# A change to a kernel

A Trainium2 kernel in raw Bass. Each change is traced through the code before it is run; then its result is given, and at the end why.

## The inputs

From the reference program:

~~~python
kernel_name = 'mk_xattn_ffn_d1_seqx_r4_0f6130'
~~~

The reference program's inputs, by name, type and shape:

~~~text
x: float32 [64, 128, 256]
ctx_768: float32 [64, 128, 192]
mask_BxS2_bk0: bool [64, 128]
L0_xattn_ln_x_g: float32 [192]
L0_xattn_ln_x_b: float32 [192]
L0_xattn_ln_l_g: float32 [256]
L0_xattn_ln_l_b: float32 [256]
L0_xattn_qn_g: float32 [64]
L0_xattn_kn_g: float32 [64]
L0_xattn_Wq: float32 [256, 256]
L0_xattn_Wkv: float32 [512, 192]
L0_xattn_Wlkv: float32 [512, 256]
L0_xattn_Wo: float32 [256, 256]
L0_xattn_bo: float32 [256]
L0_ffn_router_weight: float32 [32, 256]
L0_ffn_router_bias: float32 [32]
L0_ffn_gate_w: float32 [32, 128, 256]
L0_ffn_up_w: float32 [32, 128, 256]
L0_ffn_down_w: float32 [32, 256, 128]
L0_ffn_shared_gate_w: float32 [256, 256]
L0_ffn_shared_up_w: float32 [256, 256]
L0_ffn_shared_down_w: float32 [256, 256]
~~~

## The kernel

This version passes the check below. Parts that the changes do not touch are left out, as marked.

~~~python
import concourse.bass as bass
from concourse import mybir
from contextlib import ExitStack
P = 128
NB, D, DC = 64, 256, 192
H, DH = 4, 64
E, I, TOPK, NG = 32, 128, 4, 4
UNITS = NB // 2
T = NB * P
ROW = D + 2
TILES = (T * TOPK + E * (P - 1)) // P
SLOTS = 8
# ... lines 13 to 15 left out
KC = DC - P
LN_EPS, RMS_EPS = 1e-5, 1e-8
SCALE, ROUTE_SCALE = DH ** -0.5, 2.5
# ... lines 19 to 21 left out
class Unit:
    def __init__(self, i, par):
        self.i, self.par = i, par
        self.n = 2 * i + par
    def __add__(self, d):
        q, r = divmod(self.par + d, 2)
        return Unit(self.i + q, r)
    def exists(self):
        return 0 <= self.n < UNITS
def ge(eng, sem, value):
    if value > 0:
        eng.wait_ge(sem, value)
def upto(value, cap):
    return min(value, cap)
def at(start, n):
    return slice(start, start + n) if isinstance(start, int) else bass.ds(start, n)
def in_order(step, n):
    for s in range(n):
        step(Unit(s // 2, s % 2))
RSQRT_STEPS = 8
# ... lines 42 to 48 stand in the diff
IN_ARENA = 4
ER_DEPTH = 4
def build(nc, x, ctx, mask, ln_x_g, ln_x_b, ln_l_g, ln_l_b, qn_g, kn_g, wq, wkv, wlkv, wo, bo,
          rw, rb, gate, up, down, sgate, sup, sdown, out):
    fp32, bf16, i32, u8 = mybir.dt.float32, mybir.dt.bfloat16, mybir.dt.int32, mybir.dt.uint8
    ALU, ACT, AX = mybir.AluOpType, mybir.ActivationFunctionType, mybir.AxisListType.X
    lists = nc.dram_tensor("lists", [TILES * P, ROW], fp32).ap()
    expert_out = nc.dram_tensor("expert_out", [T * TOPK, D], fp32).ap()
    with ExitStack() as c:
        def sb(name, shape, dt=fp32):
            return c.enter_context(nc.sbuf_tensor(name, shape, dt))
        def pb(name, shape):
# ... lines 61 to 63 left out
        x1 = sb("x1", [P, NB, D])
        mr = sb("mr", [P, NB, 2])
        ident = sb("ident", [P, P])
        w_sg = sb("w_sg", [P, 2, 2 * P])
        w_su = sb("w_su", [P, 2, 2 * P])
        w_sd = sb("w_sd", [P, 2, D])
        arena = sb("arena", [P, E * 3 * D])
        used = [0]
        def part(*shape):
            n = 1
            for s in shape:
                n *= s
            v = arena[:, used[0]:used[0] + n]
            used[0] += n
            if len(shape) == 1:
                return v
            names = "abcd"[:len(shape)]
# ... lines 81 to 93 stand in the diff
        kT = part(4, 2, 2 * P)
        probs = part(2, H, 2 * P)
        probsT = part(2, 2, H * P)
        oT = part(D)
        vv = part(4 * 2, H, DH)
        spare = used[0]
        pay_mid = part(2, TOPK, ROW)
        late = 2 * E + 2 * 2 * P + 2 * TOPK * E + 2 * TOPK * ROW
        assert used[0] <= E * 3 * D - late, (used[0], E * 3 * D - late)
        used[0] = E * 3 * D - late
        w_r = part(2, E)
        n1T = part(2, 2 * P)
        wj = part(2, TOPK, E)
        pay_last = part(2, TOPK, ROW)
        early = E - -(-late // D)
        w_gu = arena[:, 0:E * 2 * D].rearrange("p (e k n) -> p e k n", e=E, k=2)
        w_dn = arena[:, E * 2 * D:E * 3 * D].rearrange("p (e n) -> p e n", e=E)
        pay = sb("pay", [P, 4, TOPK, ROW])
        mask_u8 = sb("mask_u8", [1, 4, 2, P], u8)
        mask_row = sb("mask_row", [1, 2, 2, 2, 2 * P], bf16)
        ones_row = sb("ones_row", [1, P], bf16)
# ... lines 115 to 121 stand in the diff
        stats = sb("stats", [P, 6, 6])
        mv = sb("mv", [P, 6, 2])
        va, ra, nb = sb("va", [P, 30]), sb("ra", [P, 30]), sb("nb", [P, 6])
        ry, rt = sb("ry", [P, 30]), sb("rt", [P, 30])
        nmax = sb("nmax", [P, 2, H])
        den, rden = sb("den", [P, 2, H]), sb("rden", [P, 2, H])
        esc = sb("esc", [P, 2, E])
        sc = sb("sc", [P, 2, E])
        sfc = sb("sfc", [P, 2, E])
        g8 = sb("g8", [P, 2, NG, 8])
        gs = sb("gs", [P, 2, 10])
        gr = sb("gr", [P, 2, 10])
# ... lines 134 to 141 left out
        before = sb("before", [P, 2, E], bf16)
# ... lines 143 to 152 left out
        history = sb("history", [P, UNITS, E])
# ... lines 154 to 164 left out
        hist_j = sb("hist_j", [P, UNITS * E], bf16)
# ... lines 166 to 168 left out
        ps = [pb(f"ps{n}", [P, 512]) for n in range(5)]
# ... lines 170 to 178 left out
        t_x, t_c, t_k, t_q, t_n = sem("t_x"), sem("t_c"), sem("t_k"), sem("t_q"), sem("t_n")
        e_x, e_c, e_k, e_q, e_n = sem("e_x"), sem("e_c"), sem("e_k"), sem("e_q"), sem("e_n")
        pa_full, pb_full, pc_full = sem("pa_full"), sem("pb_full"), sem("pc_full")
        pa_free, pb_free, pc_free = sem("pa_free"), sem("pb_free"), sem("pc_free")
        sq_full, ss_done, scaled = sem("sq_full"), sem("ss_done"), [sem("scaled0"), sem("scaled1")]
# ... lines 184 to 188 left out
        y_full, y_done = sem("y_full"), sem("y_done")
        pay_x, lg_full, lg_exp = sem("pay_x"), sem("lg_full"), sem("lg_exp")
# ... lines 191 to 198 left out
        ranks_read = sem("ranks_read")
# ... lines 200 to 205 left out
        rows = pay.rearrange("p a k n -> p (a k) n")
        xs = [rows[:, n, :] for n in range(SLOTS)]
        yy = [rows[:, SLOTS + n, 0:D] for n in range(SLOTS)]
# ... lines 209 to 228 left out
        def scaling(j):
            heads = raw[:, j, :].rearrange("p (g d) -> p g d", d=DH)
            return (heads, heads,
                    ra[:, 6 + 12 * j:18 + 12 * j].rearrange("p (g o) -> p g o", o=1).to_broadcast([P, 12, DH]))
        def paid(u):
            if u.n == UNITS - 1:
                return pay_last
            return pay_mid if u.n % 3 == 1 else pay[:, 0:2] if u.n % 3 == 0 else pay[:, 2:4]
        def slots(u):
            return slot[:, 3 if u.n == UNITS - 1 else u.n % 3]
# ... lines 239 to 253 left out
        def col(v, a, b):
            return v[a:b].rearrange("(p o) -> p o", o=1)
# ... lines 256 to 259 left out
        esum, e2 = part(2, D), part(2, 2, D)
        res = part(2, 2, D)
        late_set = [part(2 * D) for _ in range(4)]
# ... lines 263 to 274 left out
        @block.sync
        def _(sp):
            def load(u):
                ge(sp, hats, u.n - 1)
                ge(sp, mask_ready, u.n - 3)
                sp.dma_start(x1[:, at(2 * u.n, 2), :],
                             x[at(2 * u.n, 2)].rearrange("j p n -> p j n")).then_inc(loaded[u.par], 16)
                sp.dma_start(c_in[:, u.par], ctx[at(2 * u.n, 2)].rearrange("j p n -> p j n"))\
                  .then_inc(loaded[u.par], 16)
                sp.dma_start(mask_u8[0:1, u.n % 4], mask[0:1, at(2 * u.n, 2), :])\
                  .then_inc(loaded[u.par], 16)
            load(Unit(0, 0))
# ... lines 287 to 299 stand in the diff
            ):
                sp.dma_start(dst, src).then_inc(consts, 16)
            load(Unit(0, 1))
            for dst, src in ((w_sg, sgate), (w_su, sup), (w_sd, sdown)):
                sp.dma_start(dst[:, :, :], src.rearrange("(k p) n -> p k n", p=P)).then_inc(shared_in, 16)
            def blank_pages(at_page, n, signal):
                for m in range(0, n, FILL):
                    sp.dma_start(lists[at((at_page + m) * P, FILL * P), :].rearrange("(p k) n -> p k n", p=P),
                                 pad[:, :, :]).then_inc(signal, 16)
            def blank_unit(u):
                ge(sp, blank[u.par], BLANK_UNIT * u.i)
                blank_pages(2 * TOPK * u.n + E, 2 * TOPK, blank[u.par])
# ... lines 312 to 317 left out
            def step(s):
                if (s + 3).exists():
                    load(s + 3)
                if s.exists():
                    blank_unit(s)
                if (s + -2).exists() and s.exists():
# ... lines 324 to 327 left out
            in_order(step, UNITS + 2)
            sp.wait_ge(y_done, NB)
# ... lines 330 to 334 left out
            for b in range(3):
                sp.wait_ge(scat[b], scattered(b, UNITS))
            for par in range(2):
                sp.wait_ge(blank[par], BLANK_UNIT * UNITS // 2)
            sp.wait_ge(rows_ready, UNITS)
# ... lines 340 to 360 left out
            for v in range(UNITS):
                if v + ER_DEPTH < UNITS:
                    load_er(v + ER_DEPTH)
                store(v)
            for m in stored:
                sp.wait_ge(m, 16 * UNITS // 2)
        @block.gpsimd
        def _(pool):
            pool.memset(ident[:, :], 0.0).then_inc(q3, 1)
# ... lines 370 to 388 left out
            pool.affine_select(out=ident[:, :], in_=ident[:, :], compare_op=ALU.not_equal, fill=1.0,
# ... lines 390 to 410 left out
            def scatter(u):
                ge(pool, placed, u.n + 1)
                if (u + 2).exists():
                    pool.wait_ge(spread[u.par], 32 * (u.i + 1))
                ge(pool, rows_ready, u.n + 1)
                if u.n == 0:
                    pool.wait_ge(blank_start, 16 * E // FILL)
                ge(pool, blank[u.par], BLANK_UNIT * (u.i + 1))
                paced = (u + 4).exists()
                for j in range(2):
                    for k in range(TOPK):
                        if paced and (j, k) == (0, 2):
                            pool.wait_ge(pb_full, 2 * u.n + 10)
                        if paced and (j, k) == (0, 3):
                            pool.wait_ge(s_full, 2 * u.n + 8)
# ... lines 426 to 436 stand in the diff
            def step(s):
                a, r = s + 1, s + -3
                if a.exists():
                    add_bias(a)
                    mask_bias(a)
                if r.exists():
                    places(r)
                    scatter(r)
            mask_bias(Unit(0, 0))
            pool.wait_ge(consts, 16 * CONSTS)
            add_bias(Unit(0, 0))
            in_order(step, UNITS + 3)
# ... lines 449 to 455 left out
                scatter_tile(t, t % SLOTS)
        @block.tensor
        def _(pe):
            pe.wait_ge(consts, 16 * CONSTS)
            pe.wait_ge(made, MADE)
            def turn_inputs(u):
                pe.wait_ge(xhat, u.n + 1)
                ge(pe, e_k, 2 * u.n)
                for j in range(2):
                    for k in range(2):
                        m = pe.transpose(ps[0][:, k * D + j * P:k * D + (j + 1) * P],
                                         x_hat[:, j, k * P:(k + 1) * P], ident[:, :])
# ... lines 468 to 485 stand in the diff
                b = 2 * u.n + j
                pe.wait_ge(e_x, u.n + 1)
                tok = slice(j * P, (j + 1) * P)
                if j == 0:
# ... lines 490 to 507 stand in the diff
                tok = slice(j * P, (j + 1) * P)
# ... lines 509 to 515 stand in the diff
            def turn_k(u, j):
# ... lines 517 to 526 stand in the diff
                m.then_inc(t_k, 1)
            def turn_q(u):
                pe.wait_ge(e_k, 2 * u.n + 1)
                for k in range(2):
                    for j in range(2):
                        m = pe.transpose(ps[1][:, k * D + j * P:k * D + (j + 1) * P],
                                         raw[:, j, k * P:(k + 1) * P], ident[:, :])
                m.then_inc(t_q, 1)
            def scores(u, j):
                b = 2 * u.n + j
                pe.wait_ge(mask_ready, u.n + 1)
                pe.wait_ge(e_q, u.n + 1)
                pe.wait_ge(e_k, b + 1)
# ... lines 540 to 542 left out
                for ch in range(2):
                    for r in range(2):
                        rows = slice(r * DH, (r + 1) * DH)
                        m = pe.matmul(psS[:, r, ch], qT[rows, u.par, ch, j, :],
                                      kT[rows, 2 * u.par + j, ch, :], start=False, stop=ch == 1)
                m.then_inc(s_full, 1)
            def turn_probs(u, j):
                b = 2 * u.n + j
                pe.wait_ge(exp_done, b + 1)
                for key in range(2):
                    for g in range(H):
                        m = pe.transpose(psS[:, key].rearrange("p a n -> p (a n)")[:, g * P:(g + 1) * P],
                                         probs[:, j, g, key * P:(key + 1) * P], ident[:, :])
                m.then_inc(pt_full, 1)
            def mix_values(u, j):
                b = 2 * u.n + j
                pe.wait_ge(pt_ev, b + 1)
                pe.wait_ge(pc_free, b + 1)
                ge(pe, ot_ev, b)
                for ch in range(2):
                    for key in range(2):
                        for r in range(2):
                            g, h = 2 * r + ch, 2 * ch + r
                            m = pe.matmul(psO[r * DH:(r + 1) * DH, ch * P:(ch + 1) * P],
                                          vv[:, 4 * u.par + 2 * j + key, h, :], probsT[:, j, key, g * P:(g + 1) * P],
                                          start=key == 0, stop=key == 1)
                m.then_inc(pv_full, 1)
            def out_proj(u, j):
# ... lines 571 to 586 stand in the diff
                pe.wait_ge(ch_done, u.n + 1)
                pe.wait_ge(lg_exp, upto(u.n + 1, UNITS))
                pe.wait_ge(pc_free, upto(2 * u.n + 8, NB))
                pe.wait_ge(before_done, u.n + 1)
                for j in range(2):
                    o = ps[4][:, D + (2 + j) * E:D + (3 + j) * E]
                    pe.matmul(o, tri[:, :], chosen[:, u.par, j, :], start=True, stop=False)
                    if j == 1:
                        pe.matmul(o, ones_sq[:, :], chosen[:, u.par, 0, :], start=False, stop=False)
                    pe.matmul(o, ones_sq[:, :], before[:, u.par, :], start=False, stop=True)
                pe.matmul(ps[4][:, D + 4 * E:D + 5 * E], ones_sq[:, :], before[:, 1 - u.par, :],
                          start=True, stop=True).then_inc(pos_full, 1)
            def step(s):
                a, cc, r = s + 1, s + -2, s + -3
                scores(s, 0)
                if r.exists():
# ... lines 603 to 619 stand in the diff
                if a.exists():
                    turn_k(a, 0)
                turn_probs(s, 1)
# ... lines 623 to 638 stand in the diff
            turn_inputs(Unit(0, 1))
            in_order(step, UNITS)
            dbank = [psS[:, 0].rearrange("p a n -> p (a n)"), psS[:, 1].rearrange("p a n -> p (a n)")]
            def shared_turn(u):
                pe.wait_ge(nh, u + 1)
                ge(pe, nt_ev, u)
                for j in range(2):
                    for k in range(2):
                        m = pe.transpose(psO[:, k * D + j * P:k * D + (j + 1) * P],
                                         n1_of(u)[:, j, k * P:(k + 1) * P], ident[:, :])
                m.then_inc(nt_full, 1)
            def shared_up(u, mm):
                pe.wait_ge(nt_ev, u + 1)
                if u == 0:
                    pe.wait_ge(y_done, NB - 1 + mm)
# ... lines 654 to 667 left out
            def table_as_row():
                pe.wait_ge(table_made, 1)
                for q in range(NPT):
                    m = pe.matmul(ps[4][0:1, q * P:(q + 1) * P], tab_f[:, q:q + 1], ident[:, :], start=True, stop=True)
                m.then_inc(table_row, 1)
            last = Unit(UNITS // 2 - 1, 1)
# ... lines 674 to 699 left out
            pe.wait_ge(rows_ready, UNITS)
# ... lines 701 to 704 left out
            def turn_x(t, n):
                pe.wait_ge(xs_in[n], arrived(t))
                ge(pe, xst_ev, t - 1)
                for k in range(2):
                    m = pe.transpose(ps[n % 2][:, k * P:(k + 1) * P], xs[n][:, k * P:(k + 1) * P], ident[:, :])
# ... lines 710 to 746 left out
            for u in range(EARLY, UNITS + 1):
                if u < UNITS:
                    shared_up(u, 0)
                if u + 1 < UNITS:
                    shared_turn(u + 1)
                if u < UNITS:
# ... lines 753 to 756 left out
        def _(act):
            act.wait_ge(made, MADE)
            def normalise_x(u):
                act.wait_ge(dN, N_LINKS * (u.n + 1))
                ge(act, t_x, u.n)
                for j in range(2):
                    a = act.activation(x_hat[:, j, :], x1[:, at(2 * u.n + j, 1), :].rearrange("p a n -> p (a n)"),
                                       ACT.Identity, bias=nb[:, j:j + 1], scale=ra[:, j:j + 1])
                a.then_inc(xhat, 1)
            def normalise_c(u):
                ge(act, t_c, u.n)
                for j in range(2):
                    a = act.activation(c_hat[:, j, :], c_in[:, u.par, j, :],
                                       ACT.Identity, bias=nb[:, 2 + j:3 + j], scale=ra[:, 2 + j:3 + j])
                a.then_inc(hats, 1)
            def rows_to_scatter(u, j):
                if j == 0:
                    act.wait_ge(dN, N_LINKS * (u.n + 5))
                    if u.n != UNITS - 1:
                        ge(act, scat[u.n % 3], scattered(u.n % 3, u.n))
                many = 1 if (u + 2).exists() else TOPK
                act.activation(paid(u)[:, j, 0:many, 0:D], x1[:, at(2 * u.n + j, 1), :].to_broadcast([P, many, D]),
                               ACT.Identity, bias=nb[:, 4 + j:5 + j], scale=ra[:, 4 + j:5 + j]).then_inc(pay_x, 1)
            def inputs(u):
                act.wait_ge(t_x, u.n + 1)
                ge(act, pc_full, 2 * u.n)
                for k in range(2):
                    a = act.activation(lnT[:, k, :], ps[0][:, k * D:(k + 1) * D], ACT.Identity,
# ... lines 785 to 808 stand in the diff
                act.activation(vv[:, 4 * u.par + 2 * j + 1, :, 0:DH],
                               ps[4][:, 0:D].rearrange("p (h d) -> p h d", d=DH), ACT.Copy).then_inc(pc_free, 1)
            def exps(u, j):
                b = 2 * u.n + j
                act.wait_ge(m_done, b + 1)
                ge(act, pt_full, b - 1)
                for g in range(H):
                    a = act.activation(probs[:, j, g, :], psS[:, g // 2, g % 2], ACT.Exp,
                                       bias=nmax[:, j, g:g + 1], accum_out=den[:, j, g:g + 1])
                a.then_inc(den_done, 1)
            def weigh_probs(u, j):
                b = 2 * u.n + j
                act.wait_ge(rden_done, b + 1)
                for g in range(H):
                    a = act.activation(probs[:, j, g, :], probs[:, j, g, :], ACT.Copy, scale=rden[:, j, g:g + 1])
                a.then_inc(exp_done, 1)
            def probs_copy(u, j):
                b = 2 * u.n + j
                act.wait_ge(pt_full, b + 1)
                ge(act, pv_full, b - 1)
                for key in range(2):
                    a = act.activation(probsT[:, j, key, :], psS[:, key].rearrange("p a n -> p (a n)"), ACT.Copy)
                a.then_inc(pt_ev, 1)
            def o_copy(u, j):
                b = 2 * u.n + j
                act.wait_ge(pv_full, b + 1)
                ge(act, y_full, b)
                act.activation(oT, psO[:, 0:D], ACT.Copy).then_inc(ot_ev, 1)
# ... lines 837 to 847 stand in the diff
                ge(act, s_full, 2 * (u.n - 2) + j + 1)
                act.activation(kT[:, 2 * u.par + j].rearrange("p k n -> p (k n)"), ps[1 - j][:, :], ACT.Copy)\
                   .then_inc(e_k, 1)
            def q_copy(u):
                act.wait_ge(t_q, u.n + 1)
                act.activation(qT[:, u.par].rearrange("p k j n -> p (k j n)"), ps[1][:, :], ACT.Copy,
                               scale=gqk[:, 0:1]).then_inc(e_q, 1)
            def step(s):
                a, cc = s + 1, s + -2
# ... lines 857 to 876 stand in the diff
                exps(s, 1)
                o_copy(s, 0)
                weigh_probs(s, 1)
                if cc.exists():
                    logit_exp(cc)
                if a.exists():
                    k_copy(a, 0)
                probs_copy(s, 1)
                if a.exists():
                    k_copy(a, 1)
                    q_copy(a)
                    values_copy(a, 1)
                else:
                    rows_to_scatter(s + -1, 0)
                    rows_to_scatter(s + -1, 1)
                o_copy(s, 1)
                if (s + 2).exists():
                    inputs(s + 2)
            normalise_x(Unit(0, 0))
# ... lines 896 to 905 stand in the diff
            k_copy(Unit(0, 0), 1)
            act.wait_ge(gains, 2)
            q_copy(Unit(0, 0))
            inputs(Unit(0, 1))
            in_order(step, UNITS)
            def norm_again(u):
                ge(act, nt_full, u)
                for j in range(2):
                    b = 2 * u + j
                    a = act.activation(n1_of(u)[:, j, :], x1[:, b, :], ACT.Identity,
                                       bias=mr[:, b, 0:1], scale=mr[:, b, 1:2])
                a.then_inc(nh, 1)
            def turned(u):
                act.wait_ge(nt_full, u + 1)
                ge(act, sgu_full, 2 * u)
                act.activation(shared_set(u)[1], psO[:, :], ACT.Copy).then_inc(nt_ev, 1)
# ... lines 922 to 925 left out
            last = Unit(UNITS // 2 - 1, 1)
            act.wait_ge(scat[1], scattered(1, UNITS - 1))
            norm_again(0)
            turned(0)
            for u in range(EARLY):
                if u + 1 < EARLY:
                    if u + 1 == IN_ARENA:
                        act.wait_ge(scat[2], scattered(2, UNITS))
# ... lines 934 to 936 left out
                if u == 1:
                    act.wait_ge(blank_start, 16 * E // FILL)
                    for par in range(2):
                        act.wait_ge(blank[par], BLANK_UNIT * UNITS // 2)
# ... lines 941 to 955 left out
            def rows_copy(t, n):
                act.wait_ge(xst_full, t + 1)
                ge(act, gu_full, t - 1)
                act.activation(xsT[:, n % 2, :], ps[n % 2][:, 0:D], ACT.Copy).then_inc(xst_ev, 1)
            def weights_copy(t, n, e):
                ge(act, gu_full, t - 1)
                act.activation(w_now[n % 2], w_gu[:, at(e, 1)].rearrange("p a k n -> p (a k) n"), ACT.Copy)\
# ... lines 963 to 988 left out
            for u in range(EARLY, UNITS):
                if u + 1 < UNITS:
                    norm_again(u + 1)
                shared_silu(u, 0)
                if u + 1 < UNITS:
# ... lines 994 to 996 left out
        def _(dve):
# ... lines 998 to 1005 left out
            def parts_of(run):
                return run.exists(), (run + -4).exists()
            def input_statistics(run):
                ge(dve, loaded[run.par], 48 * (run.i + 1))
                for j in range(2):
                    dve.bn_stats(stats[:, j, :], x1[:, at(2 * run.n + j, 1), :].rearrange("p a n -> p (a n)"))
                    m = dve.bn_stats(stats[:, 2 + j, :], c_in[:, run.par, j, :])
                m.then_inc(dI, 1)
            def x1_statistics(run):
                link, n = chain(dN, N_LINKS, run)
                new, old = parts_of(run)
                if old:
                    u = run + -4
                    ge(dve, y_done, 2 * u.n + 2)
# ... lines 1020 to 1022 left out
                else:
                    link(dve.bn_stats(stats[:, 4, :], c_in[:, run.par, 0, :]))
                if new:
                    ge(dve, dI, run.n + 1)
# ... lines 1027 to 1029 left out
            def square_sums(u, j):
                b = 2 * u.n + j
                dve.wait_ge(sq_full, b + 1)
                dve.tensor_reduce(va[:, 6 + 12 * j:18 + 12 * j],
                                  sq[:, j, :].rearrange("p (g d) -> p g d", d=DH), AX, ALU.add).then_inc(ss_done, 1)
            def norms(run):
                link, n = chain(dN, N_LINKS, run)
                n[0] = 2
                new, old = parts_of(run)
                heads = run + -2
# ... lines 1040 to 1044 left out
                if heads.exists():
                    dve.wait_ge(ss_done, 2 * heads.n + 2)
                    v = va[:, 6:30]
                    m = dve.tensor_scalar(v, v, 1.0 / DH, RMS_EPS * RMS_EPS, ALU.mult, ALU.max)
                link(m)
                lo = 0 if new else 4
                top = 30 if heads.exists() else hi
                ge(dve, hats, upto(run.n, UNITS))
                ge(dve, pay_x, 2 * (run.n - 4))
                rsqrt(link, ra[:, lo:top], va[:, lo:top], ry[:, lo:top], rt[:, lo:top])
                if old:
                    u = run + -4
                    dve.scalar_tensor_tensor(mr[:, at(2 * u.n, 2), 0], mv[:, 4:6, 0], -1.0, ra[:, 4:6], ALU.mult, ALU.mult)
                    dve.tensor_copy(mr[:, at(2 * u.n, 2), 1:2], ra[:, 4:6].rearrange("p (j o) -> p j o", o=1))
                link(dve.scalar_tensor_tensor(nb[:, lo:hi], mv[:, lo:hi, 0], -1.0, ra[:, lo:hi], ALU.mult, ALU.mult))
# ... lines 1060 to 1065 stand in the diff
                dve.wait_ge(s_full, b + 1)
                ge(dve, exp_done, b - 1)
                dve.tensor_reduce(nmax[:, j, :], psS[:, :, :, :].rearrange("p r k n -> p (r k) n"), AX, ALU.max,
                                  negate=True).then_inc(m_done, 1)
            def invert_sums(u, j):
                b = 2 * u.n + j
                dve.wait_ge(den_done, b + 1)
                dve.reciprocal(rden[:, j, :], den[:, j, :]).then_inc(rden_done, 1)
            def residual(u, j):
                b = 2 * u.n + j
                dve.wait_ge(y_full, b + 1)
                dve.wait_ge(biased, u.n + 1)
                xb = x1[:, at(b, 1), :].rearrange("p a n -> p (a n)")
                dve.tensor_tensor(xb, xb, ps[2 + j][:, 0:D], ALU.add).then_inc(y_done, 1)
            def top_scores(u):
                link, n = chain(dR, R_LINKS, u)
                dve.wait_ge(lg_exp, u.n + 1)
                link(dve.tensor_scalar(esc[:, :, :], esc[:, :, :], 1.0, None, ALU.add))
                link(dve.reciprocal(sc[:, :, :], esc[:, :, :]))
# ... lines 1085 to 1126 left out
            def read_ranks(u):
# ... lines 1128 to 1132 left out
                dve.tensor_scalar(need_i[:, :], ps[4][:, D + 4 * E:D + 5 * E], float(P - 1), None, ALU.add)\
                   .then_inc(ranks_read, 1)
            def assign(u):
# ... lines 1136 to 1138 left out
                dve.wait_ge(ranks_read, u.n + 1)
# ... lines 1140 to 1160 left out
                n[0] = A_LINKS
                link(dve.tensor_tensor(code2[:, :, :], code[:, :, :], chosen[:, u.par], ALU.mult))
                for j in range(2):
                    m = dve.max(c8[:, j, :], code2[:, j, :])
                link(m)
                for j in range(2):
                    for k in range(TOPK):
                        m = dve.scalar_tensor_tensor(wj[:, j, k, :], code2[:, j, :], c8[:, j, k:k + 1], wts[:, j, :],
                                                     ALU.is_equal, ALU.mult, accum_out=paid(u)[:, j, k, D:D + 1])
                link(m)
                dve.tensor_scalar(slots(u), c8[:, :, 0:TOPK], -1.0, None, ALU.add).then_inc(rows_ready, 1)
                assert n[0] == R_LINKS, n[0]
# ... lines 1173 to 1178 stand in the diff
                    assign(r)
# ... lines 1180 to 1187 stand in the diff
                    square_sums(a, 0)
                    square_sums(a, 1)
                maxima(s, 1)
                if any(parts_of(run)) or a.exists():
                    norms(run)
                invert_sums(s, 1)
                if a.exists():
                    scale_heads(a, 0)
                    scale_heads(a, 1)
                if cc.exists():
                    top_scores(cc)
                residual(s, 0)
                if cc.exists():
# ... lines 1201 to 1204 left out
            input_statistics(Unit(0, 0))
            x1_statistics(Unit(0, 0))
            norms(Unit(0, 0))
            dve.wait_ge(consts, 16 * CONSTS)
# ... lines 1209 to 1212 left out
            input_statistics(Unit(0, 1))
            x1_statistics(Unit(0, 1))
            norms(Unit(0, 1))
            input_statistics(Unit(1, 0))
# ... lines 1217 to 1222 left out
            in_order(step, UNITS)
# ... lines 1224 to 1238 left out
            last = Unit(UNITS // 2 - 1, 1)
# ... lines 1240 to 1313 left out
            for u in range(EARLY, UNITS + 1):
                if u < UNITS:
# ... lines 1316 to 1319 left out
                while summed < min(u, (u - EARLY + 1) * UNITS // (UNITS - EARLY + 1)):
                    sum_rows(summed)
                    summed += 1
            assert summed == UNITS
def kernel(x, ctx_768, mask_BxS2_bk0, L0_xattn_ln_x_g, L0_xattn_ln_x_b, L0_xattn_ln_l_g, L0_xattn_ln_l_b,
# ... lines 1325 to 1332 left out
    arrays = dict(
        x=x, ctx=ctx_768, mask=np.asarray(mask_BxS2_bk0).reshape(1, NB, P),
        ln_x_g=L0_xattn_ln_x_g, ln_x_b=L0_xattn_ln_x_b, ln_l_g=L0_xattn_ln_l_g, ln_l_b=L0_xattn_ln_l_b,
        qn_g=L0_xattn_qn_g, kn_g=L0_xattn_kn_g,
        wq=np.asarray(L0_xattn_Wq).T, wkv=np.asarray(L0_xattn_Wkv).T, wlkv=np.asarray(L0_xattn_Wlkv).T,
# ... lines 1338 to 1347 left out
    out = nc.dram_tensor("out_0", (NB, P, D), mybir.dt.float32, kind="ExternalOutput").ap()
# ... lines 1349 to 1352 left out
~~~

## The check

Each version is built for the chip and then run in the instruction-level simulator with its race detector on. The run must end, and the outputs must be finite and agree with the reference within bounds. A version can fail by a data race, a semaphore race, a deadlock, NaN or inf, wrong values, a read of memory that it has not written, or a refusal by the build. The simulator fills memory that was never written with NaN and refuses most reads of bytes that still belong to an earlier tile. The race detector takes semaphore waits and drains, with what follows from them, as order. Queue order serves between TensorE's matmuls and transposes, except in the row-tile case below; on another engine it does not order a compute instruction's write after an earlier compute instruction's read, whatever the distance. It also counts as data races, when nothing orders them, two engines on one PSUM bank and 32-partition quadrant, reads included; two matmuls from different row tiles of one tiling mode into one bank and quadrant; and two Pool instructions in which different Q7 cores both read or both write the same 16 partitions, the cores being counted from each operand's start partition. A wait on an engine's compute instruction covers its earlier compute instructions. Most reads of SBUF or PSUM bytes last written under another tensor's name are refused, padding included.

## Change 1, to the kernel above

~~~diff
--- before.py
+++ after.py
@@ -42,7 +42,7 @@
 N_LINKS = 4 + RSQRT_STEPS
 G_LINKS, C_LINKS, A_LINKS, R_LINKS = 8, 13, 20, 23
 BLANK_UNIT = 16 * 2 * TOPK // FILL
-CONSTS = 20
+CONSTS = 26
 MADE = 16
 DESTS = 16
 EARLY = 7
@@ -81,13 +81,13 @@
             return v.rearrange(f"p ({' '.join(names)}) -> p {' '.join(names)}",
                                **dict(zip(names, shape)))
         w_lat = part(2, 3 * D)
-        w_ctx = part(2, 2 * D)
+        w_ctx = part(3, 2 * D)
         w_o = part(2, D)
         c_in = part(2, 2, DC)
         x_hat = part(2, D)
         c_hat = part(2, DC)
         lnT = part(2, 2 * P)
-        cT = part(2, 2 * P)
+        cT = part(3, P)
         sq = part(2, 3 * D)
         raw = part(2, 3 * D)
         qT = part(2, 2, 2, P)
@@ -115,7 +115,7 @@
         ones_sq = sb("ones_sq", [P, P], bf16)
         tri = sb("tri", [P, P], bf16)
         gl, bl = sb("gl", [P, 2]), sb("bl", [P, 2])
-        gx, bx = sb("gx", [P, 2]), sb("bx", [P, 2])
+        gx, bx = sb("gx", [P, 3]), sb("bx", [P, 3])
         gqk = sb("gqk", [P, 3])
         bo_b = sb("bo_b", [P, D])
         rb_b = sb("rb_b", [P, 1, E])
@@ -287,13 +287,16 @@
             for dst, src in (
                 (w_lat[:, :, 0:D], wq.rearrange("(k p) n -> p k n", p=P)),
                 (w_lat[:, :, D:3 * D], wlkv.rearrange("(k p) n -> p k n", p=P)),
-                (w_ctx[:, 0, :], wkv[0:P, :]), (w_ctx[0:KC, 1, :], wkv[P:DC, :]),
+                (w_ctx[:, 0, :], wkv[0:P, :]), (w_ctx[:, 1, :], wkv[KC:DC, :]),
+                (w_ctx[0:KC, 2, :], wkv[P:DC, :]), (w_ctx[KC:P, 2, :], wkv[0:KC, :]),
                 (w_o, wo.rearrange("(k p) n -> p k n", p=P)),
                 (w_r, rw.rearrange("(k p) n -> p k n", p=P)),
                 (gl[:, 0:1], col(ln_l_g, 0, P)), (gl[:, 1:2], col(ln_l_g, P, D)),
                 (bl[:, 0:1], col(ln_l_b, 0, P)), (bl[:, 1:2], col(ln_l_b, P, D)),
-                (gx[:, 0:1], col(ln_x_g, 0, P)), (gx[0:KC, 1:2], col(ln_x_g, P, DC)),
-                (bx[:, 0:1], col(ln_x_b, 0, P)), (bx[0:KC, 1:2], col(ln_x_b, P, DC)),
+                (gx[:, 0:1], col(ln_x_g, 0, P)), (gx[:, 1:2], col(ln_x_g, KC, DC)),
+                (gx[0:KC, 2:3], col(ln_x_g, P, DC)), (gx[KC:P, 2:3], col(ln_x_g, 0, KC)),
+                (bx[:, 0:1], col(ln_x_b, 0, P)), (bx[:, 1:2], col(ln_x_b, KC, DC)),
+                (bx[0:KC, 2:3], col(ln_x_b, P, DC)), (bx[KC:P, 2:3], col(ln_x_b, 0, KC)),
                 (gqk[0:DH, 1:2], col(qn_g, 0, DH)), (gqk[DH:P, 1:2], col(qn_g, 0, DH)),
                 (gqk[0:DH, 2:3], col(kn_g, 0, DH)), (gqk[DH:P, 2:3], col(kn_g, 0, DH)),
                 (bo_b[:, :], wide(bo)), (rb_b[:, 0, :], wide(rb)),
@@ -426,11 +429,11 @@
                         if paced and (j, k) == (1, 0):
                             pool.wait_ge(pv_full, 2 * u.n + 7)
                         if paced and (j, k) == (1, 1):
+                            pool.wait_ge(y_full, 2 * u.n + 7)
+                        if paced and (j, k) == (1, 2):
                             pool.wait_ge(pt_full, 2 * u.n + 8)
-                        if paced and (j, k) == (1, 2):
+                        if paced and (j, k) == (1, 3):
                             pool.wait_ge(pv_full, 2 * u.n + 8)
-                        if paced and (j, k) == (1, 3):
-                            pool.wait_ge(y_full, 2 * u.n + 7)
                         pool.indirect_dma_start(
                             lists, bass.IndirectOffsetOnAxis(ap=slots(u)[:, j, k:k + 1], axis=0),
                             paid(u)[:, j, k, :], None).then_inc(scat[u.n % 3], 16)
@@ -468,18 +471,20 @@
                 m.then_inc(t_x, 1)
                 pe.wait_ge(hats, u.n + 1)
                 ge(pe, e_q, u.n)
-                for j in range(2):
-                    pe.transpose(ps[1][:, j * P:(j + 1) * P], c_hat[:, j, 0:P], ident[:, :])
-                    m = pe.transpose(ps[1][0:KC, D + j * P:D + (j + 1) * P], c_hat[:, j, P:DC], ident[:, :])
+                hat = c_hat.rearrange("p j n -> p (j n)")
+                for q in range(3):
+                    m = pe.transpose(ps[1][:, q * P:(q + 1) * P], hat[:, q * P:(q + 1) * P], ident[:, :])
                 m.then_inc(t_c, 1)
             def turn_n1(u):
                 pe.wait_ge(pay_x, 2 * u.n + 2)
-                pe.wait_ge(e_x, upto(u.n + 4, UNITS))
-                pe.wait_ge(e_k, upto(2 * u.n + 6, NB))
+                pe.wait_ge(y_done, upto(2 * u.n + 3, NB))
+                pe.wait_ge(pa_free, upto(2 * u.n + 7, NB))
+                pe.wait_ge(e_k, upto(2 * u.n + 4, NB))
                 ge(pe, e_n, u.n)
+                bank = ps[2] if (u + 2).exists() else ps[0]
                 for j in range(2):
                     for k in range(2):
-                        m = pe.transpose(ps[0][:, k * D + j * P:k * D + (j + 1) * P],
+                        m = pe.transpose(bank[:, k * D + j * P:k * D + (j + 1) * P],
                                          paid(u)[:, j, 0, k * P:(k + 1) * P], ident[:, :])
                 m.then_inc(t_n, 1)
             def project_q(u, j):
@@ -490,18 +495,18 @@
                     ge(pe, y_done, 2 * u.n - 3)
                 ge(pe, pa_free, b)
                 for k in range(2):
-                    m = pe.matmul(ps[2][:, :], lnT[:, k, tok], w_lat[:, k, 0:2 * D], start=k == 0, stop=k == 1)
+                    m = pe.matmul(ps[2 - 2 * j][:, :], lnT[:, k, tok], w_lat[:, k, 0:2 * D], start=k == 0, stop=k == 1)
                 m.then_inc(pa_full, 1)
-            def project_kv(u, j):
-                b = 2 * u.n + j
+            def project_kv(u):
                 pe.wait_ge(e_c, u.n + 1)
-                tok = slice(j * P, (j + 1) * P)
-                if j == 0:
-                    ge(pe, y_done, 2 * (u.n - 1))
-                ge(pe, pb_free, b)
-                pe.matmul(ps[3][:, :], cT[:, 0, tok], w_ctx[:, 0, :], start=True, stop=False)
-                pe.matmul(ps[3][:, :], cT[0:KC, 1, tok], w_ctx[0:KC, 1, :], start=False, stop=True)\
-                  .then_inc(pb_full, 1)
+                ge(pe, y_done, 2 * (u.n - 1))
+                ge(pe, pb_free, 2 * u.n)
+                for j in range(2):
+                    pe.matmul(ps[3 - 2 * j][:, :], cT[:, 2 * j, :], w_ctx[:, j, :], start=True, stop=False)
+                for j in range(2):
+                    rows = slice(j * KC, (j + 1) * KC)
+                    m = pe.matmul(ps[3 - 2 * j][:, :], cT[rows, 1, :], w_ctx[rows, 2, :], start=False, stop=True)
+                m.then_inc(pb_full, 2)
             def project_v(u, j):
                 b = 2 * u.n + j
                 pe.wait_ge(e_x, u.n + 1)
@@ -509,7 +514,6 @@
                 ge(pe, pc_free, b)
                 if j == 0:
                     ge(pe, ranks_read, u.n - 3)
-                ge(pe, lg_exp, u.n - 3 + j)
                 for k in range(2):
                     m = pe.matmul(ps[4][:, 0:D], lnT[:, k, tok], w_lat[:, k, 2 * D:3 * D], start=k == 0, stop=k == 1)
                 m.then_inc(pc_full, 1)
@@ -517,10 +521,9 @@
                 bank = ps[1 - j]
                 pe.wait_ge(scaled[j], u.n + 1)
                 if j == 0:
-                    pe.wait_ge(e_c, u.n + 1)
+                    pe.wait_ge(pb_free, 2 * u.n + 2)
                 else:
-                    pe.wait_ge(e_x, u.n + 1)
-                    ge(pe, e_n, u.n - 2)
+                    pe.wait_ge(pa_free, 2 * u.n + 2)
                 for k in range(2):
                     pe.transpose(bank[:, k * D:k * D + P], raw[:, j, 2 * D + k * P:2 * D + (k + 1) * P], ident[:, :])
                     m = pe.transpose(bank[:, k * D + P:(k + 1) * D], raw[:, j, D + k * P:D + (k + 1) * P], ident[:, :])
@@ -571,16 +574,27 @@
                 b = 2 * u.n + j
                 pe.wait_ge(ot_ev, b + 1)
                 pe.wait_ge(pb_free, upto(2 * u.n + 4, NB))
+                if j == 0:
+                    pe.wait_ge(pa_free, upto(2 * u.n + 3, NB))
+                    ge(pe, e_n, u.n - 1)
+                else:
+                    ge(pe, lg_exp, u.n - 1)
                 for k in range(2):
                     m = pe.matmul(ps[2 + j][:, 0:D], oT[:, k * P:(k + 1) * P], w_o[:, k, :], start=k == 0, stop=k == 1)
                 m.then_inc(y_full, 1)
+            def logits_at(u):
+                return ps[3][:, 0:2 * E] if (u + 2).exists() else ps[4][:, D:D + 2 * E]
             def logits(u):
                 pe.wait_ge(e_n, u.n + 1)
-                ge(pe, ranks_read, u.n)
-                pe.wait_ge(pc_free, upto(2 * u.n + 7, NB))
+                if (u + 2).exists():
+                    pe.wait_ge(y_done, 2 * u.n + 4)
+                    pe.wait_ge(pb_free, upto(2 * u.n + 7, NB))
+                else:
+                    ge(pe, ranks_read, u.n)
+                    pe.wait_ge(pc_free, NB)
                 for j in range(2):
                     for k in range(2):
-                        m = pe.matmul(ps[4][:, D + j * E:D + (j + 1) * E], n1T[:, k, j * P:(j + 1) * P], w_r[:, k, :],
+                        m = pe.matmul(logits_at(u)[:, j * E:(j + 1) * E], n1T[:, k, j * P:(j + 1) * P], w_r[:, k, :],
                                       start=k == 0, stop=k == 1)
                 m.then_inc(lg_full, 1)
             def positions(u):
@@ -603,17 +617,17 @@
                     positions(r)
                 if a.exists():
                     project_q(a, 0)
-                    project_kv(a, 0)
+                    project_kv(a)
                     project_q(a, 1)
                 turn_probs(s, 0)
                 if cc.exists():
                     turn_n1(cc)
                 if a.exists():
-                    project_kv(a, 1)
+                    project_v(a, 0)
                 scores(s, 1)
+                mix_values(s, 0)
                 if a.exists():
-                    project_v(a, 0)
-                mix_values(s, 0)
+                    project_v(a, 1)
                 if cc.exists():
                     logits(cc)
                 out_proj(s, 0)
@@ -623,16 +637,16 @@
                 if a.exists():
                     turn_k(a, 1)
                     turn_q(a)
-                    project_v(a, 1)
                 mix_values(s, 1)
                 if (s + 2).exists():
                     turn_inputs(s + 2)
                 out_proj(s, 1)
             turn_inputs(Unit(0, 0))
-            for j in range(2):
-                project_q(Unit(0, 0), j)
-                project_kv(Unit(0, 0), j)
-                project_v(Unit(0, 0), j)
+            project_q(Unit(0, 0), 0)
+            project_kv(Unit(0, 0))
+            project_q(Unit(0, 0), 1)
+            project_v(Unit(0, 0), 0)
+            project_v(Unit(0, 0), 1)
             turn_k(Unit(0, 0), 0)
             turn_k(Unit(0, 0), 1)
             turn_q(Unit(0, 0))
@@ -785,24 +799,33 @@
                                        bias=bl[:, k:k + 1], scale=gl[:, k:k + 1])
                 a.then_inc(e_x, 1)
                 act.wait_ge(t_c, u.n + 1)
-                act.activation(cT[:, 0, :], ps[1][:, 0:D], ACT.Identity, bias=bx[:, 0:1], scale=gx[:, 0:1])
-                act.activation(cT[0:KC, 1, :], ps[1][0:KC, D:2 * D], ACT.Identity,
-                               bias=bx[0:KC, 1:2], scale=gx[0:KC, 1:2]).then_inc(e_c, 1)
+                for q, g in ((0, 0), (1, 2), (2, 1)):
+                    a = act.activation(cT[:, q, :], ps[1][:, q * P:(q + 1) * P], ACT.Identity,
+                                       bias=bx[:, g:g + 1], scale=gx[:, g:g + 1])
+                a.then_inc(e_c, 1)
             def projected_q(u, j):
                 b = 2 * u.n + j
                 act.wait_ge(pa_full, b + 1)
                 ge(act, ss_done, b - 1)
-                act.activation(sq[:, j, 0:2 * D], ps[2][:, :], ACT.Square)
+                a = act.activation(sq[:, j, 0:2 * D], ps[2 - 2 * j][:, :], ACT.Square)
+                if j == 1:
+                    a.then_inc(sq_full, 1)
                 ge(act, t_q, u.n)
-                act.activation(raw[:, j, 0:2 * D], ps[2][:, :], ACT.Copy).then_inc(pa_free, 1)
+                act.activation(raw[:, j, 0:2 * D], ps[2 - 2 * j][:, :], ACT.Copy).then_inc(pa_free, 1)
             def projected_kv(u, j):
                 b = 2 * u.n + j
                 act.wait_ge(pb_full, b + 1)
-                act.activation(sq[:, j, 2 * D:3 * D], ps[3][:, 0:D], ACT.Square).then_inc(sq_full, 1)
-                act.activation(raw[:, j, 2 * D:3 * D], ps[3][:, 0:D], ACT.Copy)
+                bank = ps[3 - 2 * j]
+                if j == 1:
+                    ge(act, ss_done, b - 1)
+                a = act.activation(sq[:, j, 2 * D:3 * D], bank[:, 0:D], ACT.Square)
+                if j == 0:
+                    a.then_inc(sq_full, 1)
+                ge(act, t_q, u.n)
+                act.activation(raw[:, j, 2 * D:3 * D], bank[:, 0:D], ACT.Copy)
                 ge(act, pv_full, 2 * u.n - 3 + j)
                 act.activation(vv[:, 4 * u.par + 2 * j, :, 0:DH],
-                               ps[3][:, D:2 * D].rearrange("p (h d) -> p h d", d=DH), ACT.Copy).then_inc(pb_free, 1)
+                               bank[:, D:2 * D].rearrange("p (h d) -> p h d", d=DH), ACT.Copy).then_inc(pb_free, 1)
             def values_copy(u, j):
                 b = 2 * u.n + j
                 act.wait_ge(pc_full, b + 1)
@@ -837,11 +860,13 @@
             def n1_copy(u):
                 act.wait_ge(t_n, u.n + 1)
                 ge(act, lg_full, u.n)
-                act.activation(n1T.rearrange("p k n -> p (k n)"), ps[0][:, :], ACT.Copy).then_inc(e_n, 1)
+                act.activation(n1T.rearrange("p k n -> p (k n)"), (ps[2] if (u + 2).exists() else ps[0])[:, :], ACT.Copy)\
+                   .then_inc(e_n, 1)
             def logit_exp(u):
                 act.wait_ge(lg_full, u.n + 1)
                 ge(act, ch_done, u.n)
-                act.activation(esc[:, :, :].rearrange("p j e -> p (j e)"), ps[4][:, D:D + 2 * E], ACT.Exp,
+                act.activation(esc[:, :, :].rearrange("p j e -> p (j e)"),
+                               ps[3][:, 0:2 * E] if (u + 2).exists() else ps[4][:, D:D + 2 * E], ACT.Exp,
                                scale=-1.0).then_inc(lg_exp, 1)
             def k_copy(u, j):
                 act.wait_ge(t_k, 2 * u.n + j + 1)
@@ -857,20 +882,21 @@
                 if cc.exists():
                     rows_to_scatter(cc, 0)
                     rows_to_scatter(cc, 1)
+                if (s + 2).exists():
+                    normalise_x(s + 2)
                 exps(s, 0)
                 if a.exists():
                     projected_q(a, 0)
                 weigh_probs(s, 0)
                 if a.exists():
                     projected_kv(a, 0)
+                    projected_kv(a, 1)
+                probs_copy(s, 0)
+                if a.exists():
                     projected_q(a, 1)
-                probs_copy(s, 0)
                 if cc.exists():
                     n1_copy(cc)
-                if a.exists():
-                    projected_kv(a, 1)
                 if (s + 2).exists():
-                    normalise_x(s + 2)
                     normalise_c(s + 2)
                 if a.exists():
                     values_copy(a, 0)
@@ -896,10 +922,12 @@
             normalise_c(Unit(0, 0))
             act.wait_ge(consts, 16 * CONSTS)
             inputs(Unit(0, 0))
-            for j in range(2):
-                projected_q(Unit(0, 0), j)
-                projected_kv(Unit(0, 0), j)
-                values_copy(Unit(0, 0), j)
+            projected_q(Unit(0, 0), 0)
+            projected_kv(Unit(0, 0), 0)
+            projected_kv(Unit(0, 0), 1)
+            projected_q(Unit(0, 0), 1)
+            values_copy(Unit(0, 0), 0)
+            values_copy(Unit(0, 0), 1)
             normalise_x(Unit(0, 1))
             normalise_c(Unit(0, 1))
             k_copy(Unit(0, 0), 0)
@@ -1060,6 +1088,7 @@
                 assert n[0] == N_LINKS
             def scale_heads(u, j):
                 dve.wait_ge(pb_free, 2 * u.n + j + 1)
+                dve.wait_ge(pa_free, 2 * u.n + j + 1)
                 dve.tensor_tensor(*scaling(j), ALU.mult).then_inc(scaled[j], 1)
             def maxima(u, j):
                 b = 2 * u.n + j
@@ -1173,6 +1202,8 @@
             def step(s):
                 a, cc, r = s + 1, s + -2, s + -3
                 run = s + 3
+                if run.exists():
+                    input_statistics(run)
                 maxima(s, 0)
                 if r.exists():
                     read_ranks(r)
@@ -1180,8 +1211,6 @@
                 invert_sums(s, 0)
                 if r.exists():
                     find_slots(r)
-                if run.exists():
-                    input_statistics(run)
                 if any(parts_of(run)):
                     x1_statistics(run)
                 if a.exists():
~~~

### Trace

1. Hunks in order.
- CONSTS 20 to 26.
- `w_ctx` 2 to 3 slabs; `cT` from 2x256 to 3x128 (arena). `gx`, `bx` from 2 to 3 columns.
- Constant loads for `w_ctx`, `gx`, `bx`.
- Pool pacing: `y_full` wait moved to (1,1), the others shifted.
- PE: context transposes (ps[1]), `turn_n1` bank ps[2] or ps[0], `project_q` j=1 to ps[0], `project_kv` for both j into ps[3] and ps[1] with `pb_full` +2, `lg_exp` wait dropped in `project_v`, `turn_k` waits, `out_proj` waits, logits in ps[3] or ps[4], step order and prologue.
- ACT: matching banks, `sq_full` placement, order, `normalise_x` earlier.
- DVE: `pa_free` wait in `scale_heads`; `input_statistics` at the head of a step.

2. Constants. `w_ctx` 2 loads become 4, `gx` 2 become 4, `bx` 2 become 4: +6, so 26 agrees. Each column of `gx` and `bx` is filled on 0:64 and 64:128, and slab 2 of `w_ctx` likewise, so nothing is read unwritten.

3. Arena. Floats: w_lat 1536, w_ctx 1536, w_o 512, c_in 384, x_hat 512, c_hat 384, lnT 512, cT 384, sq 1536, raw 1536, qT 1024, kT 2048, probs 2048, probsT 2048, oT 256, vv 2048 give `spare` 18304; pay_mid 2064 gives 20368. `late` is 64+512+256+2064 = 2896, so the cap is 24576-2896 = 21680. The assert holds. How `spare` is used later is left out.

4. Does the packed context compute the same product? Flat columns of `c_hat` are j0:0..191, j1:0..191. q=0 is j0 features 0..127; q=1 is j0 128..191 over j1 0..63; q=2 is j1 64..191. ACT pairs (q,g) = (0,0),(1,2),(2,1): gain column 2 holds P:DC on top and 0:KC below, column 1 holds KC:DC. Weights: j=0 uses `cT[:,0]` with wkv[0:P] and rows 0:64 with wkv[P:DC]; j=1 uses `cT[:,2]` with wkv[KC:DC] and rows 64:128 with wkv[0:KC]. All 192 features occur once. Correct.

5. Do the two row tiles collide? Rows 0:64 write ps[3], rows 64:128 write ps[1]: different banks. The accumulation groups are open together but in separate banks, so `first_mm` clears, which the Trainium skill's PSUM page bounds to one bank and its quadrants, do not meet. The full-height matmul precedes each K=64 one in its bank, but is of another tiling mode. Matmuls complete in program order by the skill's TensorE page, so `m.then_inc(pb_full, 2)` on the last also covers ps[3]. The increment of 2 is unusual, as the skill's overview has compute semaphores step by 1; ACT needs 2u+1 and 2u+2, and both are met after the pair. A small doubt about legality stays.

6. ps[0] at step s, a=s+1. `project_q(a,1)` follows `e_x` a+1, so `inputs(a)` has read the bank, and `turn_inputs(a)` had waited `e_k` 2a. `turn_k(a,1)` waits `pa_free` 2a+2, the second copy by `projected_q(a,1)`. `turn_inputs(s+2)` waits `e_k` 2s+4. n1 left this bank inside the loop, so the dropped `e_n` wait closes.

7. ps[1]. `project_kv(a)` waits `e_c` a+1; the transposes before it waited `e_q` a. `turn_k(a,0)` waits `pb_free` 2a+2, hence both kv copies. `turn_q` waits `e_k` 2a+1. Ordered.

8. ps[2]. Order: q(a,0), n1(s-2), out_proj(s,0). `turn_n1` waits `pa_free` 2(s-2)+7 = 2s+3 (copy of q(a,0)) and `y_done` 2s-1 (residual(s-1,0)). `out_proj(s,0)` waits `e_n` s-1, which is n1_copy(s-2). The next q(a+1,0) has its `y_done` wait 2u-3. For s=0, cc is absent and its waits vanish; `out_proj(0,0)` still waits `pa_free` 3, the copy of q(1,0). For s=31, a is absent: `pa_free` is capped at 64 and cc=29 uses ps[2].

9. ps[3]. kv(a), logits(s-2), out_proj(s,1). kv waits `y_done` 2s; logits waits `pb_free` 2(s-2)+7 = 2s+3, the copy of kv(a,0), and `y_done` 2s. `out_proj(s,1)` waits `lg_exp` s-1, which is logit_exp(s-2). The next kv follows out_proj on PE and waits residual(s,1). Closed.

10. ps[4]. With logits gone inside the loop, `project_v(a,0)` needs only `pc_free` 2a and `ranks_read` s-2. `project_v(a,1)` waits `pc_free` 2a+1. `positions` waits `pc_free` 2s+2. For the last two units, logits return here and wait `pc_free` 64 and `ranks_read` u; positions(u) waits `lg_exp` u+1. Their n1 goes to ps[0] after `pa_free` 64 and `e_k` 64. `y_done` 64 for u=31 is already implied by `pay_x`, since that x1 statistic waits it. The tail's call order is left out.

11. Do `sq` and `raw` hold? ACT order is q(a,0), kv(a,0), kv(a,1), q(a,1). `sq_full` rises at kv(a,0) and q(a,1): values 2a+1 and 2a+2 mean `sq[0]` and `sq[1]` complete. Overwriting: q(a,0) waits `ss_done` 2a-1, kv(a,1) and q(a,1) wait 2a. `raw` writes wait `t_q` a, after the earlier turn_k. `scale_heads` now waits both `pb_free` and `pa_free`, needed since q(a,1) comes after kv(a,1). `vv` keeps its `pv_full` wait. `cT` and `lnT` are rewritten after `pc_full` 2(s+2), a later PE instruction than kv.

12. Cycle between PE and ACT? PE stalls at q(a,1) for `pa_free` 2a+1, which ACT reaches after exps(s,0), served by scores(s,0). PE at project_v(a,1) needs values_copy(a,0); before it ACT needs turn_probs(s,0), n1(s-2) and project_v(a,0), all earlier on PE. out_proj(s,0) needs o_copy(s,0) after exps(s,1), hence maxima(s,1), hence square_sums(a,1) and q(a,1), earlier. norms(s+3) needs `hats` s+3, and ACT's normalise_c(s+2) stands before exps(s,1). out_proj(s,1) needs logit_exp(s-2), which ACT issues before the k copies. No cycle. Prologue: q0, kv, q1, v0, v1 agree on both engines.

13. `normalise_x(s+2)` early needs dN from norms(s+2), in DVE step s-1; `rows_to_scatter(s-2)` just before it already waits the same count. `x_hat` is free after `t_x` s+2. norms(s+3) cannot overwrite `nb` before `hats` s+3.

14. `input_statistics(s+3)` first in DVE step s: can its load depend on later DVE work? load(s+3) waits `hats` s+2, from ACT step s-1, and `mask_ready` s. The SP lines for unit s-2 are left out; the `spread` counts suggest row copies, but that remains unproved. The rewrite of `stats[:, 0:4]` follows run s+2's aggregate; norms(s+2) chains on it by `link` with `n[0] = 2`, though the helper is left out. No fault printed.

15. Pacing: scatter(s-3) waits `pb_full` 2s+4, `s_full` 2s+2, `pv_full` 2s+1, `y_full` 2s+1, `pt_full` 2s+2, `pv_full` 2s+2, now in PE's issue order. The last paced u=27 asks `pb_full` 64, which is reached.

16. No printed line yields a fault. Riskiest is n1 and logits sharing ps[2] and ps[3] with the output projection; `ge(pe, e_n, u.n - 1)` and `ge(pe, lg_exp, u.n - 1)` close it. Remaining doubt lies in the hidden tail, arena reuse after `spare`, and the increment by 2. A pass is forecast.

Verdict before the run: it passes the check (chance of passing: 80 in 100).

### Result

The version passed the check. It also gave the right result on a Trainium2 chip.

## Why change 1 passed

A near version deadlocked:

~~~text
DeadlockException: Deadlock detected!
simulate(): machine quiescent with 27 timeline(s) still parked — deadlock:
  core 0 I-107: parked on SemWait { wait: SyncWait { sync_type: semaphore, id: 107, ant_name: Some("hats"), wait_mode: sem_ge_imm, wait_value: Some(3), wait_reg: None }, receive_overhead_ns: 0 }
  core 0 I-1492: parked on SemWait { wait: SyncWait { sync_type: semaphore, id: 129, ant_name: Some("s_full"), wait_mode: sem_ge_imm, wait_value: Some(3), wait_reg: None }, receive_overhead_ns: 35 }
[cut]
~~~

From that version to this one:

~~~diff
--- before.py
+++ after.py
@@ -883,4 +883,6 @@
                     rows_to_scatter(cc, 0)
                     rows_to_scatter(cc, 1)
+                if (s + 2).exists():
+                    normalise_x(s + 2)
                 exps(s, 0)
                 if a.exists():
@@ -896,5 +898,5 @@
                     n1_copy(cc)
                 if (s + 2).exists():
-                    normalise_x(s + 2)
+                    normalise_c(s + 2)
                 if a.exists():
                     values_copy(a, 0)
@@ -904,6 +906,4 @@
                 if cc.exists():
                     logit_exp(cc)
-                if (s + 2).exists():
-                    normalise_c(s + 2)
                 if a.exists():
                     k_copy(a, 0)
~~~

The place most open to deadlock is the reordered ACT step, where ACT and DVE wait on each other. In DVE step s, `norms(run)` with run = s+3 stands before `invert_sums(s, 1)` and executes `ge(dve, hats, upto(run.n, UNITS))`, so it needs `hats` at s+3. Only `normalise_c(s + 2)` raises `hats` to that value. It must therefore precede everything in ACT's step that needs `invert_sums(s, 1)`, first of all `weigh_probs(s, 1)`, which waits for `rden_done`.

This version issues `normalise_c(s + 2)` after `n1_copy(cc)` and before `exps(s, 1)`, so the order holds.

The near version issued it after `logit_exp(cc)`, hence after `weigh_probs(s, 1)`. At s = 0, `norms` for run 3 waits for `hats` 3, which only `normalise_c` for unit 2 gives. That stands behind `weigh_probs(0, 1)`, which needs `rden_done` 2 from `invert_sums(0, 1)`, which is queued behind that `norms`: a cycle. The message shows `hats` parked at 3. I-107 is likely that wait in `norms` or SP's `load` of unit 4, which waits for the same value. I-1492, on `s_full` 3, likely only follows.

The rule comes from the code: each in-order queue must issue a signal before any wait that depends on its consumer.

The trace in hindsight. Step 12 decided it: "ACT's normalise_c(s+2) stands before exps(s,1)" is the very order the near version broke, though the step did not name the link through `weigh_probs(s, 1)` and `invert_sums(s, 1)`.

Step 3 is false: "c_in 384" should be 768, since `part(2, 2, DC)` is 2 x 2 x 192. So "`spare` 18304" should be 18688, and "pay_mid 2064 gives 20368" should be 20752. The cap of 21680 still holds.

Steps 3, 10, 14 and 16 left points to lines left out: arena use after `spare`, the tail's call order, the SP lines and the `link` helper. The passing run settles these for the check, and the increment of 2 in step 5 as well.

To carry over. When a producer such as `normalise_c` moves within an engine's in-order step, list the waits now ahead of it and check that none depends, through another engine's queue, on an instruction behind the consumer of its signal.
